# A change to a kernel

A Trainium2 kernel in Tile for eight cores. Each change is traced through the code before it is run; then its result is given, and at the end why.

## The inputs

From the reference program:

~~~python
kernel_name = 'mk_macaron_d1_jaxref_r4_98a085'
_drawn_inputs = setup_float32
def setup_float32(seed: int=0):
    np.random.seed(seed)
    _w = jnp.asarray
    def _L0_attn_setup():
        import jax, jax.numpy as jnp
        import numpy as np
        B, T = (4, 512)
        D_MODEL = 256
        N_HEADS = 8
        HEAD_DIM = 64
        KV_LRANK = 64
        def _orthogonalize_per_head(w):
            chunks = w.reshape(N_HEADS, HEAD_DIM, D_MODEL)
            def ns(m):
                A = m @ m.T
                Bm = 1.5 * jnp.eye(HEAD_DIM, dtype=m.dtype) - 0.5 * A
                return Bm @ m
            return jax.vmap(ns)(chunks).reshape(w.shape)
        key = jax.random.key(0)
        ks = jax.random.split(key, 6)
        def lin(k, out_dim, in_dim):
            bound = 1.0 / np.sqrt(in_dim)
            return jax.random.uniform(k, (out_dim, in_dim), jnp.float32, -bound, bound)
        Wq = _orthogonalize_per_head(lin(ks[0], N_HEADS * HEAD_DIM, D_MODEL))
        return {'x': jax.random.normal(ks[1], (B, T, D_MODEL), jnp.float32), 'Wq': Wq, 'Wkv_down': lin(ks[2], KV_LRANK, D_MODEL), 'Wk_up': lin(ks[3], N_HEADS * HEAD_DIM, KV_LRANK), 'Wv_up': lin(ks[4], N_HEADS * HEAD_DIM, KV_LRANK), 'Wo': lin(ks[5], D_MODEL, N_HEADS * HEAD_DIM)}
    _L0_attn_in = _L0_attn_setup()
    def _L0_ffn_setup():
        import jax, jax.numpy as jnp
        import numpy as np
        B, S, H, I, E = (2, 1024, 256, 128, 8)
        key = jax.random.key(0)
        ks = jax.random.split(key, 5)
        scale_h = 1.0 / np.sqrt(H)
        scale_i = 1.0 / np.sqrt(I)
        return {'hidden_states': jax.random.normal(ks[0], (B, S, H), dtype=jnp.float32), 'gate_w': jax.random.normal(ks[1], (E, H), dtype=jnp.float32) * scale_h, 'w_gate': jax.random.normal(ks[2], (E, I, H), dtype=jnp.float32) * scale_h, 'w_up': jax.random.normal(ks[3], (E, I, H), dtype=jnp.float32) * scale_h, 'w_down': jax.random.normal(ks[4], (E, H, I), dtype=jnp.float32) * scale_i}
    _L0_ffn_in = _L0_ffn_setup()
    _d = {'L0_attn_x': _L0_attn_in['x'], 'L0_attn_Wq': _L0_attn_in['Wq'], 'L0_attn_Wkv_down': _L0_attn_in['Wkv_down'], 'L0_attn_Wk_up': _L0_attn_in['Wk_up'], 'L0_attn_Wv_up': _L0_attn_in['Wv_up'], 'L0_attn_Wo': _L0_attn_in['Wo'], 'L0_ffn_gate_w': _L0_ffn_in['gate_w'], 'L0_ffn_w_gate': _L0_ffn_in['w_gate'], 'L0_ffn_w_up': _L0_ffn_in['w_up'], 'L0_ffn_w_down': _L0_ffn_in['w_down']}
    _x0 = _d['L0_attn_x']
    _d['L0_attn_x'] = jax.random.normal(jax.random.fold_in(jax.random.key(0), 1), (4, 1024, 256), dtype=_x0.dtype)
    del _x0
    return _d
def setup_float32(seed=0):
    import zlib
    import numpy as np
    out = dict(_drawn_inputs(seed))
    spreads = {}
    factors = {'L0_attn_Wq': 3.989,
     'L0_attn_Wkv_down': 4.05,
     'L0_attn_Wk_up': 3.821,
     'L0_attn_Wv_up': 3.5,
     'L0_attn_Wo': 3.448}
    for name, (base, spread) in spreads.items():
        noise = np.random.default_rng([zlib.crc32(name.encode()), seed]).standard_normal(out[name].shape)
        drawn = base * np.exp(spread * noise) if base else spread * noise
        out[name] = jnp.asarray(drawn.astype(out[name].dtype))
    for name, factor in factors.items():
        out[name] = (out[name] * factor).astype(out[name].dtype)
    return out
def setup_inputs():
    return {k: jnp.asarray(v).astype(jnp.bfloat16) for k, v in setup_float32(0).items()}
~~~

## The kernel

This version passes the check below.

~~~python
import contextlib
import concourse.bass as bass
import concourse.tile as tile
from concourse import mybir
from concourse.libnrt import PhysicalAddress, get_dma_mask_from_physical, logical_to_physical_core_id
from concourse.masks import make_identity
F32 = mybir.dt.float32
BF = mybir.dt.bfloat16
HF = mybir.dt.float16
ALU = mybir.AluOpType
ACT = mybir.ActivationFunctionType
AX = mybir.AxisListType
ENG = mybir.EngineType
T = 4
D = 256
E = 8
SHIFT = 60.0
def _core(arm, rank):
    logical = arm.logical - arm.logical % 8 + rank
    phys = logical_to_physical_core_id(logical, arm.node_id_4)
    pa = PhysicalAddress.from_phys(phys, node_id=arm.node_id_4)
    return pa, get_dma_mask_from_physical(arm.pa.phys, phys)
def kernel(tc, ins, outs):
    nc = tc.nc
    v, s, g, pe = nc.vector, nc.scalar, nc.gpsimd, nc.tensor
    out = outs[0]
    x_d = ins["L0_attn_x"][:, :, :].flatten_outer_dims()
    with contextlib.ExitStack() as st:
        const = st.enter_context(tc.tile_pool(name="const", bufs=1))
        work = st.enter_context(tc.tile_pool(name="work", bufs=2))
        ps = st.enter_context(tc.tile_pool(name="ps", bufs=2, space=bass.MemoryType.PSUM))
        def bank(tag, name, shape, dt=F32):
            return ps.tile(list(shape), dt, name=name, tag=tag, bufs={"S": 3, "gut": 2}.get(tag, 1))
        x_sb = const.tile([128, T, D], BF, name="x_sb")
        x_v = x_d.rearrange("(p t) d -> p t d", t=T)
        wg_sb = const.tile([128, E, D], BF, name="wg_sb")
        wu_sb = const.tile([128, E, D], BF, name="wu_sb")
        gw_sb = const.tile([8, D], BF, name="gw_sb")
        wg_v = ins["L0_ffn_w_gate"][:, :, :].rearrange("e i d -> i e d")
        wu_v = ins["L0_ffn_w_up"][:, :, :].rearrange("e i d -> i e d")
        nc.sync.dma_start(out=x_sb[:, 0:2], in_=x_v[:, 0:2])
        nc.scalar.dma_start(out=x_sb[:, 2:4], in_=x_v[:, 2:4])
        nc.sync.dma_start(out=gw_sb[:], in_=ins["L0_ffn_gate_w"][:, :])
        nc.scalar.dma_start(out=wu_sb[:, 0:4], in_=wu_v[:, 0:4])
        nc.sync.dma_start(out=wg_sb[:, 0:4], in_=wg_v[:, 0:4])
        nc.scalar.dma_start(out=wu_sb[:, 4:8], in_=wu_v[:, 4:8])
        nc.sync.dma_start(out=wg_sb[:, 4:8], in_=wg_v[:, 4:8])
        wd_sb = const.tile([128, E, 2, 128], BF, name="wd_sb")
        nc.sync.dma_start(out=wd_sb[:], in_=ins["L0_ffn_w_down"][:, :, :].rearrange("e (h a) i -> h e a i", a=2))
        wkv_sb = const.tile([64, D], BF, name="wkv_sb")
        nc.sync.dma_start(out=wkv_sb[:], in_=ins["L0_attn_Wkv_down"][:, :])
        wq_sb = const.tile([128, 4, D], BF, name="wq_sb")
        nc.sync.dma_start(out=wq_sb[:], in_=ins["L0_attn_Wq"][:, :].rearrange("(j o) d -> o j d", o=128))
        warm = const.tile([128, 512], HF, name="warm")
        v.memset(warm[:], 1.0)
        idh = const.tile([128, 128], HF, name="idh")
        idb = const.tile([128, 128], BF, name="idb")
        make_identity(nc, idh[:])
        make_identity(nc, idb[:])
        mhalf = const.tile([128, T], F32, name="mhalf")
        g.memset(mhalf[:], -0.5)
        em8 = const.tile([128, E], F32, name="em8")
        g.iota(em8[:], pattern=[[1, E]], base=-E, channel_multiplier=0, allow_small_or_imprecise_dtypes=True)
        ones_h = warm[:, 0:128]
        bias_c = const.tile([128, 1], F32, name="bias_c")
        g.memset(bias_c[:], -SHIFT)
        wk_bd = const.tile([128, 4, 128], BF, name="wk_bd")
        wv_bd = const.tile([128, 4, 128], BF, name="wv_bd")
        g.memset(wk_bd[:], 0.0)
        g.memset(wv_bd[:], 0.0)
        for w_bd, nm in ((wk_bd, "L0_attn_Wk_up"), (wv_bd, "L0_attn_Wv_up")):
            src = ins[nm][:, :].rearrange("(j two o) r -> two o j r", two=2, o=64)
            for a in range(2):
                nc.sync.dma_start(out=w_bd[a * 64:(a + 1) * 64, :, a * 64:(a + 1) * 64], in_=src[a])
        wo_sb = const.tile([128, 2, 512], BF, name="wo_sb")
        nc.sync.dma_start(out=wo_sb[:], in_=ins["L0_attn_Wo"][:, :].rearrange("(a m) o -> m a o", a=2))
        CW = 256 + 2 * 66
        mine = const.tile([128, 2, CW], HF, name="mine")
        peer = const.tile([128, 2, CW], HF, name="peer")
        def latT(kv, kt):
            return kv[:, kt // 2, (kt % 2) * 128:(kt % 2 + 1) * 128]
        def ltok(kv, kt):
            o = 256 + (kt % 2) * 66
            return kv[:, kt // 2, o:o + 65]
        def ltoks(c):
            return mine[:, c, 256:].rearrange("p (t r) -> p t r", t=2)
        for c in range(2):
            g.memset(ltoks(c)[:, :, 64:66], 1.0)
        gath = const.tile([128, 8, T, D], BF, name="gath")
        osb = const.tile([128, T, D], BF, name="osb")
        cctx = tc.collective(replica_groups=[list(range(8))], shared_outs=[peer[:], gath[:]], sems=5)
        cc = st.enter_context(cctx)
        s.preload_act_table(ACT.Silu)
        pw = bank("S", "pw", [128, 512])
        for _ in range(9):
            pe.matmul(pw[:], lhsT=ones_h, rhs=warm[:], start=True, stop=True)
        def layernorm(src, n, nm, tag="misc", ev=None):
            stats = work.tile([128, n, 6], F32, name="stats" + nm)
            mv = work.tile([128, n, 2], F32, name="mv" + nm)
            vpe = work.tile([128, n], F32, name="vpe" + nm)
            rstd = work.tile([128, n], F32, name="rstd" + nm)
            xn = work.tile([128, n, D], HF, name="xn" + nm)
            for t in range(n):
                v.bn_stats(stats[:, t, :], src(t))
            for t in range(n):
                v.bn_aggr(mv[:, t, :], stats[:, t, :])
            v.tensor_scalar_add(vpe[:], mv[:, :, 1], 1e-5)
            g.tensor_tensor(out=rstd[:], in0=vpe[:], in1=mhalf[:, :n], op=ALU.pow)
            for t in range(n):
                v.tensor_scalar(out=xn[:, t, :], in0=src(t), scalar1=mv[:, t, 0:1], scalar2=rstd[:, t:t + 1],
                                op0=ALU.subtract, op1=ALU.mult)
            pt = bank(tag, "pt_x", [128, 2, n, 128], HF)
            for t in range(n):
                for c in range(2):
                    last = pe.transpose(pt[:, c, t, :], xn[:, t, c * 128:(c + 1) * 128], idh[:])
            xnT = work.tile([128, 2, n, 128], HF, name="xnT" + nm)
            (ev or v.tensor_copy)(xnT[:], pt[:])
            return xn, xnT, last
        def route(xn, xnT, n, nm, tag="misc", out=None):
            pl = bank(tag, "pl", [128, n, E])
            for t in range(n):
                for c in range(2):
                    pe.matmul(pl[:, t, :], lhsT=xnT[:, c, t, :], rhs=gwT[:, c, :], start=(c == 0), stop=(c == 1))
            mx = work.tile([128, n], F32, name="mx" + nm)
            v.tensor_reduce(out=mx[:], in_=pl[:], axis=AX.X, op=ALU.max)
            th = work.tile([128, n], F32, name="th" + nm)
            with tc.high_priority():
                s.activation(th[:], mx[:], ACT.Tanh, scale=0.5)
            eq = work.tile([128, n, E], F32, name="eq" + nm)
            v.tensor_tensor(out=eq[:], in0=pl[:], in1=mx[:].unsqueeze(2).to_broadcast([128, n, E]), op=ALU.is_equal)
            v.tensor_tensor(out=eq[:], in0=eq[:], in1=em8[:].unsqueeze(1).to_broadcast([128, n, E]), op=ALU.mult)
            rw = work.tile([128, n], F32, name="rw" + nm)
            v.tensor_scalar(out=rw[:], in0=th[:], scalar1=0.5, scalar2=0.5, op0=ALU.mult, op1=ALU.add)
            drw = work.tile([128, n, 128], HF, name="drw" + nm)
            for t in range(n):
                v.tensor_scalar_mul(drw[:, t, :], idh[:], rw[:, t:t + 1])
            px = bank(tag, "px", [128, 2, n, 128])
            for c in range(2):
                for t in range(n):
                    pe.matmul(px[:, c, t, :], lhsT=xn[:, t, c * 128:(c + 1) * 128], rhs=drw[:, t, :], start=True, stop=True)
            xsT = out[0] if out else work.tile([128, 2, n * 128], HF, name="xsT" + nm)
            v.tensor_copy(xsT if out else xsT[:], px[:].rearrange("p c t q -> p c (t q)"))
            sel = work.tile([128, n], F32, name="sel" + nm)
            v.tensor_reduce(out=sel[:], in_=eq[:], axis=AX.X, op=ALU.min)
            dsel = work.tile([128, n, 128], HF, name="dsel" + nm)
            for t in range(n):
                v.tensor_scalar_mul(dsel[:, t, :], idh[:], sel[:, t:t + 1])
            psel = bank(tag, "psel", [128, n * 128])
            pe.matmul(psel[:], lhsT=ones_h, rhs=dsel[:].rearrange("p t q -> p (t q)"), start=True, stop=True)
            selb = out[1] if out else work.tile([128, n * 128], BF, name="selb" + nm)
            with tc.high_priority():
                s.copy(selb if out else selb[:], psel[:])
            return xsT, selb
        def gate_up(pg, pu, e, xsT):
            for w, p in ((wgT, pg), (wuT, pu)):
                for c in range(2):
                    pe.matmul(p, lhsT=w[:, c, e, :], rhs=xsT[:, c, :], start=(c == 0), stop=(c == 1))
        class Experts:
            def __init__(self, xsT, selb, n, m, nm, tag, mul, silu=False, ytag="py"):
                self.xsT, self.selb, self.n, self.m, self.nm, self.tag, self.mul, self.silu = xsT, selb, n, m, nm, tag, mul, silu
                self.steps, self.ytag = E // m, ytag
                self.h = {}
            def act(self, i):
                n, m, q, nm = self.n, self.m, self.n * 128, self.nm
                gu = bank(self.tag, "gu", [128, 2, m * q])
                for k in range(m):
                    gate_up(gu[:, 0, k * q:(k + 1) * q], gu[:, 1, k * q:(k + 1) * q], i * m + k, self.xsT)
                th = work.tile([128, m * q], BF, name="th" + nm)
                with tc.high_priority():
                    self.last = s.activation(th[:], gu[:, 0, :], ACT.Silu if self.silu else ACT.Tanh,
                                             scale=1.0 if self.silu else 0.5)
                um = work.tile([128, m, q], BF, name="um" + nm)
                for k in range(m):
                    v.scalar_tensor_tensor(out=um[:, k, :], in0=self.selb, scalar=float(i * m + k - E),
                                           in1=gu[:, 1, k * q:(k + 1) * q], op0=ALU.is_equal, op1=ALU.mult)
                ga = th
                if not self.silu:
                    ga = work.tile([128, m * q], BF, name="ga" + nm)
                    v.scalar_tensor_tensor(out=ga[:], in0=th[:], scalar=1.0, in1=gu[:, 0, :], op0=ALU.add, op1=ALU.mult)
                self.h[i] = h = work.tile([128, m * q], BF, name="h" + nm, bufs=4)
                eng = self.mul[i] if isinstance(self.mul, (list, tuple)) else self.mul
                eng.tensor_tensor(out=h[:], in0=um[:].rearrange("p i q -> p (i q)"), in1=ga[:], op=ALU.mult)
            def down(self, i):
                n, m, q = self.n, self.m, self.n * 128
                if i == 0:
                    self.py = bank(self.ytag, "py", [128, n, D])
                for k in range(m):
                    for t in range(n):
                        pe.matmul(self.py[:, t, :], lhsT=self.h[i][:, k * q + t * 128:k * q + (t + 1) * 128],
                                  rhs=wdT[:, i * m + k].rearrange("p a m -> p (a m)"),
                                  start=(i == 0 and k == 0 and t == 0), stop=(i == self.steps - 1 and k == m - 1),
                                  skip_group_check=True)
            def run(self, lo=0, hi=None):
                for i in range(lo, self.steps if hi is None else hi):
                    self.act(i)
                    if i:
                        self.down(i - 1)
                if hi is None:
                    self.down(self.steps - 1)
        def ffn_out(py, dst, src, n, k=0.25):
            for t in range(n):
                v.scalar_tensor_tensor(out=dst(t).rearrange("p (m a) -> p a m", a=2),
                                       in0=py[:, t, :].rearrange("p (a m) -> p a m", a=2), scalar=k,
                                       in1=src(t).rearrange("p (m a) -> p a m", a=2), op0=ALU.mult, op1=ALU.add)
        def tiles(buf, t0):
            return lambda t: buf[:, t0 + t, :]
        gwT = const.tile([128, 2, E], BF, name="gwT")
        pt = bank("gut", "pt_gw", [128, 2, E], BF)
        for c in range(2):
            pe.transpose(pt[:, c, :], gw_sb[:, c * 128:(c + 1) * 128], idb[:8, :8])
        s.copy(gwT[:], pt[:])
        wgT = const.tile([128, 2, E, 128], BF, name="wgT")
        wuT = const.tile([128, 2, E, 128], BF, name="wuT")
        wdT = const.tile([128, E, 2, 128], BF, name="wdT")
        def gu_weights(half):
            for dst, srct in ((wuT, wu_sb), (wgT, wg_sb)):
                pt = bank("S", "pt_w", [128, 2, 4, 128], BF)
                for e in range(4):
                    for c in range(2):
                        pe.transpose(pt[:, c, e, :], srct[:, 4 * half + e, c * 128:(c + 1) * 128], idb[:])
                for c in range(2):
                    s.copy(dst[:, c, 4 * half:4 * half + 4, :], pt[:, c])
        def d_weights(half):
            pt = bank("pc", "pt_wd", [128, 4, 2, 128], BF)
            for e in range(4):
                for a in range(2):
                    pe.transpose(pt[:, e, a, :], wd_sb[:, half * 4 + e, a, :], idb[:])
            (s.copy, v.tensor_copy)[half](wdT[:, half * 4:half * 4 + 4], pt[:])
        r1 = []
        xn, xnT, last_t = layernorm(tiles(x_sb, 0), 2, "a")
        r1.append(route(xn, xnT, 2, "a"))
        with tc.issue_after(last_t.ins):
            gu_weights(0)
        xn, xnT, _ = layernorm(tiles(x_sb, 2), 2, "a", "gut")
        r1.append(route(xn, xnT, 2, "a", "gut"))
        with tc.issue_after(last_t.ins):
            gu_weights(1)
            d_weights(0)
            d_weights(1)
        x1 = const.tile([128, T, D], F32, name="x1")
        qbd = const.tile([128, T, 4, 2, 128], HF, name="qbd")
        def project(c):
            ev = (s.copy, v.tensor_copy)[c]
            hn, hT, _ = layernorm(tiles(x1, 2 * c), 2, "a", "misc", ev)
            hTf = hT[:].rearrange("p c t q -> p c (t q)")
            pk = bank("gut", "pk", [128, 256])
            for cc2 in range(2):
                pe.matmul(pk[:], lhsT=wkvT[:, cc2].rearrange("p a r -> p (a r)"), rhs=hTf[:, cc2, :],
                          start=(cc2 == 0), stop=(cc2 == 1))
            ev(mine[:, c, 0:256], pk[:])
            pkt = bank("gut", "pkt", [128, 2, 64])
            for t in range(2):
                for cc2 in range(2):
                    pe.matmul(pkt[:, t, :], lhsT=hT[:, cc2, t, :], rhs=wkvT[:, cc2, 0, :], start=(cc2 == 0), stop=(cc2 == 1))
            ev(ltoks(c)[:, :, 0:64], pkt[:])
            for jj in range(2):
                pq = bank("gut", "pq", [128, 2, 2, 128])
                for i in range(2):
                    for cc2 in range(2):
                        pe.matmul(pq[:, i].rearrange("p t q -> p (t q)"), lhsT=m_sb[:, cc2, 2 * jj + i, :], rhs=hTf[:, cc2, :],
                                  start=(cc2 == 0), stop=(cc2 == 1))
                for a in range(2):
                    (s.copy, v.tensor_copy)[a](
                        qbd[a * 64:(a + 1) * 64, 2 * c:2 * c + 2, 2 * jj:2 * jj + 2, a, :].rearrange("p t i q -> p i t q"),
                        pq[a * 64:(a + 1) * 64])
        for a in range(2):
            v.memset(qbd[(1 - a) * 64:(2 - a) * 64, :, :, a, :], 0.0)
        wkvT = const.tile([128, 2, 2, 64], HF, name="wkvT")
        m_sb = const.tile([128, 2, 4, 128], HF, name="m_sb")
        fa = Experts(r1[0][0], r1[0][1][:], 2, 1, "e1", "S", v, True)
        fb = Experts(r1[1][0], r1[1][1][:], 2, 1, "e1", "S", (v, v, g, g, v, v, v, v), True)
        fa.run()
        ffn_out(fa.py, tiles(x1, 0), tiles(x_sb, 0), 2, 0.5)
        pt = bank("gut", "pt_kv", [128, 2, 64], BF)
        for c in range(2):
            pe.transpose(pt[:, c, :], wkv_sb[:, c * 128:(c + 1) * 128], idb[:64, :64])
        for a in range(2):
            s.copy(wkvT[:, :, a, :], pt[:])
        for c in range(2):
            pm = bank("gut", "pm", [128, 4, 128])
            for j in range(4):
                pe.matmul(pm[:, j, :], lhsT=wq_sb[:, j, c * 128:(c + 1) * 128], rhs=wk_bd[:, j, :], start=True, stop=True)
            s.mul(m_sb[:, c], pm[:], 0.125)
        project(0)
        fb.run(0, 6)
        def send(i, c):
            for arm in tc.SwitchCoreId([ENG.Pool]):
                pa, mask = _core(arm, (arm.logical % 8) ^ 1)
                cc.remote_dma(peer[:, c], mine[:, c], remote_sem=cc.sems[i], pid=pa.pnc, routing_id=pa.rid,
                              dma_engine_mask=mask)
        ctxn = const.tile([128, T, 4, 128], HF, name="ctxn")
        recs = const.tile([128, T, 2, 2, 2], F32, name="recs")
        x2 = const.tile([128, T, D], F32, name="x2")
        class Group:
            def __init__(self, t, kv, combos):
                self.t, self.kv, self.combos = t, kv, combos
                sc = bank("S", "sc", [128, 2, 256])
                for i, (j, kt) in enumerate(combos):
                    pe.matmul(sc[:, i, :], lhsT=latT(kv, kt), rhs=qbd[:, t, j].rearrange("p a q -> p (a q)"),
                              start=True, stop=True)
                self.p = work.tile([128, 2, 2, 128], BF, name="p_sb", bufs=24)
                self.exp = s.activation(self.p[:].rearrange("p i a q -> p i (a q)"), sc[:], ACT.Exp, bias=-SHIFT)
        def reduce(t, jp, groups):
            pc = bank("pc", "pc", [128, 2, 2, 65])
            for n, gr in enumerate(groups):
                for i, (j, kt) in enumerate(gr.combos):
                    for a in range(2):
                        pe.matmul(pc[:, j % 2, a, :], lhsT=gr.p[:, i, a, :], rhs=ltok(gr.kv, kt),
                                  start=(n == 0 and i == 0 and a == 0), stop=(n == len(groups) - 1), skip_group_check=True)
            rec = recs[:, t, jp]
            v.reciprocal(rec, pc[:, :, :, 64])
            v.tensor_tensor(out=ctxn[:, t, 2 * jp:2 * jp + 2, :].rearrange("p j (a r) -> p j a r", a=2),
                            in0=pc[:, :, :, 0:64], in1=rec.unsqueeze(3).to_broadcast([128, 2, 2, 64]), op=ALU.mult)
        def quarter(t, kv, jp, c):
            return [Group(t, kv, [(j, 2 * c), (j, 2 * c + 1)]) for j in (2 * jp, 2 * jp + 1)]
        send(0, 0)
        fb.run(6)
        with tc.issue_after(fb.last.ins):
            s.preload_act_table(ACT.Exp)
        ffn_out(fb.py, tiles(x1, 2), tiles(x_sb, 2), 2, 0.5)
        project(1)
        cc.wait_inc(cc.sems[0], 16, acquire=[peer[:, 0]])
        early = {}
        for kv in (mine, peer):
            for t in range(2):
                for jp in range(2):
                    early.setdefault((t, jp), []).extend(quarter(t, kv, jp, 0))
        send(1, 1)
        cc.wait_inc(cc.sems[1], 16, acquire=[peer[:, 1]])
        woT = const.tile([128, 4, 256], BF, name="woT")
        pt = bank("gut", "pt_wo", [128, 4, 256], BF)
        for j in range(4):
            for a in range(2):
                pe.transpose(pt[:, j, a * 128:(a + 1) * 128], wo_sb[:, a, j * 128:(j + 1) * 128], idb[:])
        v.tensor_copy(woT[:], pt[:])
        w2 = const.tile([128, 4, 256], HF, name="w2")
        for k in range(2):
            pm = bank("gut", "pw2", [128, 2, 256])
            for jj in range(2):
                j = 2 * k + jj
                pe.matmul(pm[:, jj, :], lhsT=wv_bd[:, j, :], rhs=woT[:, j, :], start=True, stop=True)
            v.tensor_copy(w2[:, 2 * k:2 * k + 2], pm[:])
        for t in range(2):
            for kv in (mine, peer):
                for jp in range(2):
                    early[t, jp].extend(quarter(t, kv, jp, 1))
            for jp in range(2):
                reduce(t, jp, early[t, jp])
        def at2(buf, t):
            sl = buf[:, t:t + 1] if isinstance(t, int) else buf[:, bass.ds(t, 1)]
            return sl.rearrange("p o d -> p (o d)") if len(buf.shape) == 3 else sl.rearrange("p o j r -> p (o j r)")
        def out_proj(t):
            ct = at2(ctxn, t)
            pt = bank("misc", "pt_c", [128, 4, 128], HF)
            for j in range(4):
                pe.transpose(pt[:, j, :], ct[:, j * 128:(j + 1) * 128], idh[:])
            ctT = work.tile([128, 4, 128], HF, name="ctT")
            v.tensor_copy(ctT[:], pt[:])
            po = bank("misc", "po", [128, 256])
            for j in range(4):
                pe.matmul(po[:], lhsT=ctT[:, j, :], rhs=w2[:, j, :], start=(j == 0), stop=(j == 3))
            v.tensor_tensor(out=at2(x2, t), in0=po[:], in1=at2(x1, t), op=ALU.add)
        xs_all = const.tile([128, T, 2, 128], HF, name="xs_all")
        sb_all = const.tile([128, T, 128], BF, name="sb_all")
        xn_all = const.tile([128, T, D], HF, name="xn_all")
        def norm2(t):
            xt = at2(x2, t)
            stats = work.tile([128, 6], F32, name="statsb")
            mv = work.tile([128, 2], F32, name="mvb")
            vpe = work.tile([128, 1], F32, name="vpeb")
            rstd = work.tile([128, 1], F32, name="rstdb")
            v.bn_stats(stats[:], xt)
            v.bn_aggr(mv[:], stats[:])
            v.tensor_scalar_add(vpe[:], mv[:, 1:2], 1e-5)
            g.tensor_tensor(out=rstd[:], in0=vpe[:], in1=mhalf[:, 0:1], op=ALU.pow)
            v.tensor_scalar(out=at2(xn_all, t), in0=xt, scalar1=mv[:, 0:1], scalar2=rstd[:], op0=ALU.subtract, op1=ALU.mult)
        def route2(t):
            xn = at2(xn_all, t)
            pt = bank("misc", "pt_x", [128, 2, 128], HF)
            for c in range(2):
                pe.transpose(pt[:, c, :], xn[:, c * 128:(c + 1) * 128], idh[:])
            xnT = work.tile([128, 2, 128], HF, name="xnTb")
            v.tensor_copy(xnT[:], pt[:])
            pl = bank("misc", "pl", [128, E])
            for c in range(2):
                pe.matmul(pl[:], lhsT=xnT[:, c, :], rhs=gwT[:, c, :], start=(c == 0), stop=(c == 1))
            mx = work.tile([128, 1], F32, name="mxb")
            v.tensor_reduce(out=mx[:], in_=pl[:], axis=AX.X, op=ALU.max)
            th = work.tile([128, 1], F32, name="thb")
            s.activation(th[:], mx[:], ACT.Tanh, scale=0.5)
            eq = work.tile([128, E], F32, name="eqb")
            v.scalar_tensor_tensor(out=eq[:], in0=pl[:], scalar=mx[:], in1=em8[:], op0=ALU.is_equal, op1=ALU.mult)
            sel = work.tile([128, 1], F32, name="selb")
            v.tensor_reduce(out=sel[:], in_=eq[:], axis=AX.X, op=ALU.min)
            dsel = work.tile([128, 128], HF, name="dselb")
            v.tensor_scalar_mul(dsel[:], idh[:], sel[:])
            rw = work.tile([128, 1], F32, name="rwb")
            v.tensor_scalar(out=rw[:], in0=th[:], scalar1=0.5, scalar2=0.5, op0=ALU.mult, op1=ALU.add)
            drw = work.tile([128, 128], HF, name="drwb")
            v.tensor_scalar_mul(drw[:], idh[:], rw[:])
            px = bank("misc", "px", [128, 3, 128])
            pe.matmul(px[:, 2, :], lhsT=ones_h, rhs=dsel[:], start=True, stop=True)
            for c in range(2):
                pe.matmul(px[:, c, :], lhsT=xn[:, c * 128:(c + 1) * 128], rhs=drw[:], start=True, stop=True)
            s.copy(at2(sb_all, t), px[:, 2, :])
            v.tensor_copy(at2(xs_all, t), px[:, 0:2, :].rearrange("p c q -> p (c q)"))
        def ffn2(t, tag, silu=False, mul=g, ytag="py"):
            f2 = Experts(at2(xs_all, t).rearrange("p (c q) -> p c q", c=2), at2(sb_all, t), 1, 2, "e2" + tag, tag, mul, silu, ytag)
            f2.t = t
            return f2
        def fin2(f2):
            ffn_out(f2.py, lambda _: at2(osb, f2.t), lambda _: at2(x2, f2.t), 1, 0.5 if f2.silu else 0.25)
        def chain(t):
            with tc.high_priority():
                out_proj(t)
                if t < T - 1:
                    norm2(t)
                    route2(t)
        def attention(t):
            for jp in range(2):
                gs = [gr for c in range(2) for kv in (mine, peer) for gr in quarter(t, kv, jp, c)]
                reduce(t, jp, gs)
            return gs[-1].exp
        chain(0)
        chain(1)
        attention(2)
        chain(2)
        f2 = ffn2(0, "gut")
        f2.run()
        fin2(f2)
        last_exp = attention(3)
        chain(3)
        ok = work.tile([128, T * 8], F32, name="ok")
        rf = recs[:].rearrange("p t i j a -> p (t i j a)")
        v.tensor_scalar(out=ok[:], in0=rf, scalar1=2.0 ** -100, scalar2=None, op0=ALU.is_ge)
        v.scalar_tensor_tensor(out=ok[:], in0=rf, scalar=2.0 ** 100, in1=ok[:], op0=ALU.is_le, op1=ALU.mult)
        okm = work.tile([128, 1], HF, name="okm")
        v.tensor_reduce(out=okm[:], in_=ok[:], axis=AX.X, op=ALU.min)
        pf = bank("pc", "pf", [1, 1])
        pe.matmul(pf[:], lhsT=okm[:], rhs=ones_h[:, 0:1], start=True, stop=True)
        flag = const.tile([1, 1], mybir.dt.int32, name="flag")
        v.tensor_copy(flag[:], pf[:])
        with tc.issue_after(last_exp.ins):
            with tc.high_priority():
                s.preload_act_table(ACT.Silu)
        def exact():
            qf = qbd[:].rearrange("p t j a q -> p (t j a) q")
            cf = ctxn[:].rearrange("p t j (a r) -> p (t j a) r", a=2)
            with tc.For_i(0, T) as t:
                with tc.For_i(0, 8) as j:
                    i = t * 8 + j
                    sp = []
                    mxs = work.tile([128, 2], F32, name="mxs")
                    for h, kv in enumerate((mine, peer)):
                        sq = bank("S", "sq", [128, 2, 256])
                        for c in range(2):
                            pe.matmul(sq[:, c, :], lhsT=qf[:, bass.ds(i, 1), :].rearrange("p o q -> p (o q)"),
                                      rhs=kv[:, c, 0:256], start=True, stop=True)
                        v.tensor_reduce(out=mxs[:, h:h + 1], in_=sq[:].rearrange("p c k -> p (c k)"), axis=AX.X, op=ALU.max)
                        sp.append(sq)
                    nm = work.tile([128, 1], F32, name="nmx")
                    v.tensor_reduce(out=nm[:], in_=mxs[:], axis=AX.X, op=ALU.max, negate=True)
                    pt = bank("gut", "pt_p", [128, 8, 128], BF)
                    for h in range(2):
                        pq = work.tile([128, 512], BF, name="pq_sb")
                        s.activation(pq[:], sp[h][:].rearrange("p c k -> p (c k)"), ACT.Exp, bias=nm[:])
                        for k in range(4):
                            pe.transpose(pt[:, 4 * h + k, :], pq[:, k * 128:(k + 1) * 128], idb[:])
                    pT = work.tile([128, 8, 128], BF, name="pT_sb")
                    v.tensor_copy(pT[:], pt[:])
                    po = bank("pc", "pcx", [128, 65])
                    for k in range(8):
                        pe.matmul(po[:], lhsT=pT[:, k, :], rhs=ltok((mine, peer)[k // 4], k % 4), start=(k == 0), stop=(k == 7))
                    rc = work.tile([128, 1], F32, name="rcx")
                    v.reciprocal(rc[:], po[:, 64:65])
                    v.tensor_scalar(out=cf[:, bass.ds(i, 1), :].rearrange("p o r -> p (o r)"),
                                    in0=po[:, 0:64], scalar1=rc[:], scalar2=None, op0=ALU.mult)
                out_proj(t)
                norm2(t)
                route2(t)
                f2 = ffn2(t, "gut", True)
                f2.run()
                fin2(f2)
        count = nc.values_load(flag[0:1, 0:1], min_val=0, max_val=128)
        with tc.If(count < 128):
            exact()
        of = out[:, :, :].flatten_outer_dims().rearrange("(r p t) d -> r p t d", r=8, t=T)
        def gather(i, lo, hi):
            for arm in tc.SwitchCoreId([ENG.Pool, ENG.SP]):
                r = arm.logical % 8
                if r == 0:
                    nc.sync.dma_start(out=of[0][:, lo:hi], in_=osb[:, lo:hi])
                    n = sum(get_dma_mask_from_physical(_core(arm, q)[0].phys, arm.pa.phys).bit_count() for q in range(1, 8))
                    cc.wait_inc(cc.sems[2 + i], n, acquire=[gath[:, :, lo:hi]])
                    for q in range(1, 8, 2):
                        q2 = min(q + 2, 8)
                        nc.sync.dma_start(out=of[q:q2, :, lo:hi].rearrange("r p t d -> p r t d"), in_=gath[:, q:q2, lo:hi])
                else:
                    pa, mask = _core(arm, 0)
                    cc.remote_dma(gath[:, r, lo:hi], osb[:, lo:hi], remote_sem=cc.sems[2 + i], pid=pa.pnc,
                                  routing_id=pa.rid, dma_engine_mask=mask)
        with tc.high_priority():
            norm2(3)
            route2(3)
        f1 = ffn2(1, "gut", True, (v, g, v, g))
        f1.run()
        fin2(f1)
        gather(0, 0, 2)
        f2 = ffn2(2, "S", True, (g, v, g, v), "pc")
        f2.run()
        fin2(f2)
        f3 = ffn2(3, "gut", True, v)
        f3.run(0, 2)
        gather(1, 2, 3)
        f3.run(2)
        fin2(f3)
        gather(2, 3, 4)
def input_shard_spec():
    return {"L0_attn_x": (("core_a", "core_b"), "hbm", None)}
~~~

## The check

Each version is built for the chip and then run in the instruction-level simulator with its race detector on. The run must end, and the outputs must be finite and agree with the reference within bounds. A version can fail by a data race, a semaphore race, a deadlock, NaN or inf, wrong values, a read of memory that it has not written, or a refusal by the build. The simulator fills memory that was never written with NaN and refuses most reads of bytes that still belong to an earlier tile. Tile gives a tile its slot at its first write; tiles of one tag take their slots in the order in which the code first writes them, while other ready work may be reordered; a deadlock over slots is found when the kernel is built. The race detector takes semaphore waits and drains, with what follows from them, as order. Queue order serves between TensorE's matmuls and transposes, except in the row-tile case below; on another engine it does not order a compute instruction's write after an earlier compute instruction's read, whatever the distance. It also counts as data races, when nothing orders them, two engines on one PSUM bank and 32-partition quadrant, reads included; two matmuls from different row tiles of one tiling mode into one bank and quadrant; and two Pool instructions in which different Q7 cores both read or both write the same 16 partitions, the cores being counted from each operand's start partition. A wait on an engine's compute instruction covers its earlier compute instructions. Most reads of SBUF or PSUM bytes last written under another tensor's name are refused, padding included.

## Change 1, to the kernel above

~~~diff
--- before.py
+++ after.py
@@ -87,8 +87,11 @@
         for c in range(2):
             g.memset(ltoks(c)[:, :, 64:66], 1.0)
         gath = const.tile([128, 8, T, D], BF, name="gath")
+        redo = const.tile([128, 8, T, D], BF, name="redo")
         osb = const.tile([128, T, D], BF, name="osb")
-        cctx = tc.collective(replica_groups=[list(range(8))], shared_outs=[peer[:], gath[:]], sems=5)
+        okm = const.tile([128, 1], HF, name="okm")
+        oks = const.tile([128, 8, 1], HF, name="oks")
+        cctx = tc.collective(replica_groups=[list(range(8))], shared_outs=[peer[:], gath[:], redo[:], oks[:]], sems=8)
         cc = st.enter_context(cctx)
         s.preload_act_table(ACT.Silu)
         pw = bank("S", "pw", [128, 512])
@@ -346,6 +349,21 @@
                     early[t, jp].extend(quarter(t, kv, jp, 1))
             for jp in range(2):
                 reduce(t, jp, early[t, jp])
+        of = out[:, :, :].flatten_outer_dims().rearrange("(r p t) d -> r p t d", r=8, t=T)
+        def gather(i, lo, hi, buf=gath):
+            for arm in tc.SwitchCoreId([ENG.Pool, ENG.SP]):
+                r = arm.logical % 8
+                if r == 0:
+                    nc.sync.dma_start(out=of[0][:, lo:hi], in_=osb[:, lo:hi])
+                    n = sum(get_dma_mask_from_physical(_core(arm, q)[0].phys, arm.pa.phys).bit_count() for q in range(1, 8))
+                    cc.wait_inc(cc.sems[2 + i], n, acquire=[buf[:, :, lo:hi]])
+                    for q in range(1, 8, 2):
+                        q2 = min(q + 2, 8)
+                        nc.sync.dma_start(out=of[q:q2, :, lo:hi].rearrange("r p t d -> p r t d"), in_=buf[:, q:q2, lo:hi])
+                else:
+                    pa, mask = _core(arm, 0)
+                    cc.remote_dma(buf[:, r, lo:hi], osb[:, lo:hi], remote_sem=cc.sems[2 + i], pid=pa.pnc,
+                                  routing_id=pa.rid, dma_engine_mask=mask)
         def at2(buf, t):
             sl = buf[:, t:t + 1] if isinstance(t, int) else buf[:, bass.ds(t, 1)]
             return sl.rearrange("p o d -> p (o d)") if len(buf.shape) == 3 else sl.rearrange("p o j r -> p (o j r)")
@@ -428,18 +446,15 @@
         f2 = ffn2(0, "gut")
         f2.run()
         fin2(f2)
+        gather(0, 0, 1)
         last_exp = attention(3)
         chain(3)
         ok = work.tile([128, T * 8], F32, name="ok")
         rf = recs[:].rearrange("p t i j a -> p (t i j a)")
         v.tensor_scalar(out=ok[:], in0=rf, scalar1=2.0 ** -100, scalar2=None, op0=ALU.is_ge)
         v.scalar_tensor_tensor(out=ok[:], in0=rf, scalar=2.0 ** 100, in1=ok[:], op0=ALU.is_le, op1=ALU.mult)
-        okm = work.tile([128, 1], HF, name="okm")
         v.tensor_reduce(out=okm[:], in_=ok[:], axis=AX.X, op=ALU.min)
-        pf = bank("pc", "pf", [1, 1])
-        pe.matmul(pf[:], lhsT=okm[:], rhs=ones_h[:, 0:1], start=True, stop=True)
-        flag = const.tile([1, 1], mybir.dt.int32, name="flag")
-        v.tensor_copy(flag[:], pf[:])
+        cc.remote_dma_broadcast_einops(oks[:], okm[:], remote_sem=cc.sems[6], repeat="R p f -> S p R f")
         with tc.issue_after(last_exp.ins):
             with tc.high_priority():
                 s.preload_act_table(ACT.Silu)
@@ -481,39 +496,31 @@
                 f2 = ffn2(t, "gut", True)
                 f2.run()
                 fin2(f2)
-        count = nc.values_load(flag[0:1, 0:1], min_val=0, max_val=128)
-        with tc.If(count < 128):
+        with tc.issue_after(last_exp.ins):
+            f1 = ffn2(1, "gut", True, (v, g, v, g))
+            f1.run()
+            fin2(f1)
+            f2 = ffn2(2, "S", True, v, "pc")
+            f2.run(0, 2)
+            gather(1, 1, 2)
+            f2.run(2)
+            fin2(f2)
+            f3 = ffn2(3, "gut", True, v)
+            f3.run(0, 2)
+            gather(2, 2, 3)
+            f3.run(2)
+            fin2(f3)
+        gather(3, 3, 4)
+        cc.wait_inc(cc.sems[6], 16, acquire=[oks[:]])
+        pf = bank("misc", "pf", [1, 8])
+        pe.matmul(pf[:], lhsT=ones_h[:, 0:1], rhs=oks[:].rearrange("p r f -> p (r f)"), start=True, stop=True)
+        flag = const.tile([1, 1], mybir.dt.int32, name="flag")
+        sm = const.tile([1, 1], F32, name="sm")
+        v.tensor_reduce(out=sm[:], in_=pf[:], axis=AX.X, op=ALU.add)
+        v.tensor_copy(flag[:], sm[:])
+        count = nc.values_load(flag[0:1, 0:1], min_val=0, max_val=1024)
+        with tc.If(count < 1024):
             exact()
-        of = out[:, :, :].flatten_outer_dims().rearrange("(r p t) d -> r p t d", r=8, t=T)
-        def gather(i, lo, hi):
-            for arm in tc.SwitchCoreId([ENG.Pool, ENG.SP]):
-                r = arm.logical % 8
-                if r == 0:
-                    nc.sync.dma_start(out=of[0][:, lo:hi], in_=osb[:, lo:hi])
-                    n = sum(get_dma_mask_from_physical(_core(arm, q)[0].phys, arm.pa.phys).bit_count() for q in range(1, 8))
-                    cc.wait_inc(cc.sems[2 + i], n, acquire=[gath[:, :, lo:hi]])
-                    for q in range(1, 8, 2):
-                        q2 = min(q + 2, 8)
-                        nc.sync.dma_start(out=of[q:q2, :, lo:hi].rearrange("r p t d -> p r t d"), in_=gath[:, q:q2, lo:hi])
-                else:
-                    pa, mask = _core(arm, 0)
-                    cc.remote_dma(gath[:, r, lo:hi], osb[:, lo:hi], remote_sem=cc.sems[2 + i], pid=pa.pnc,
-                                  routing_id=pa.rid, dma_engine_mask=mask)
-        with tc.high_priority():
-            norm2(3)
-            route2(3)
-        f1 = ffn2(1, "gut", True, (v, g, v, g))
-        f1.run()
-        fin2(f1)
-        gather(0, 0, 2)
-        f2 = ffn2(2, "S", True, (g, v, g, v), "pc")
-        f2.run()
-        fin2(f2)
-        f3 = ffn2(3, "gut", True, v)
-        f3.run(0, 2)
-        gather(1, 2, 3)
-        f3.run(2)
-        fin2(f3)
-        gather(2, 3, 4)
+            gather(5, 0, T, redo)
 def input_shard_spec():
     return {"L0_attn_x": (("core_a", "core_b"), "hbm", None)}
~~~

### Trace

1. The diff, in order.
- Setup hunk: adds `redo` [128, 8, T, D] BF, moves `okm` to `const`, adds `oks` [128, 8, 1] HF, lists `redo` and `oks` in `shared_outs`, and raises `sems` from 5 to 8.
- Hunk after the early reduces: `of` and `gather` move up, and `gather` gains a `buf` argument.
- Hunk after `fin2(f2)` of tile 0: adds `gather(0, 0, 1)`. The local count matmul, `pf` and `flag` go; a broadcast of `okm` into `oks` on `cc.sems[6]` arrives.
- Last hunk: `f1`, `f2`, `f3` and their gathers move in front of the branch. The wait on `cc.sems[6]`, a [1, 8] sum and the limit 1024 follow, and the branch gains `gather(5, 0, T, redo)`. The old tail goes, including the block `norm2(3)`, `route2(3)`.

2. Space. `redo` takes 8*4*256*2 = 16384 bytes per partition; `oks`, `okm`, `sm` and `flag` are tiny. Among the largest `const` tiles are `gath` at 16384, `qbd` at 8192 and the weight tiles `wg_sb`, `wu_sb`, `wd_sb`, `wgT`, `wuT` and `wdT` at 4096 each. The 24 `p_sb` slots take 24*1024 = 24576. These are well short of about 208 KiB, so the growth is no concern.

3. Semaphore indices. `send` uses 0 and 1. `gather` uses 2 + i: i = 0, 1, 2, 3 give 2, 3, 4, 5; the broadcast uses 6; i = 5 gives 7. Eight exist, indices 0 to 7, and none is shared.

4. Gather ranges and their producers. The four calls cover [0,1), [1,2), [2,3), [3,4), so all four tiles are sent. `gather(0, 0, 1)` follows `fin2` for tile 0. `gather(1, 1, 2)` follows `fin2(f1)`, `gather(2, 2, 3)` follows `fin2(f2)`, and `gather(3, 3, 4)` follows `fin2(f3)`. Each send reads an `osb` slice after its writer in the code. Does core 0's wait on peers close a cycle? A peer reaches its own gather without waiting on core 0 beyond the two K/V exchanges, which were sent earlier, and the collective's ready signals. No cycle appears.

5. The branch. Each `okm` value is 0 or 1, the ones matmul sums 128 partitions into eight columns, and `tensor_reduce` adds the eight. A clean run gives 8*128 = 1024, exact in fp32. `count < 1024` is then false. `pf` is written by the matmul before `v.tensor_reduce` reads it, and takes a `misc` bank. The reduction's one PSUM input is legal for VectorE, and `sm` is written before the copy into `flag`. The count of 16 for `oks` depends on how many increments the broadcast posts, and the lines that decide it are not printed.

6. The removed block. The old tail had
`with tc.high_priority():`
`    norm2(3)`
`    route2(3)`
after the branch and before `f1`. Does something else now do this work for tile 3? The unchanged `chain` reads
`out_proj(t)`
`if t < T - 1:`
`    norm2(t)`
`    route2(t)`
With T = 4 the guard is t < 3. `chain(0)`, `chain(1)` and `chain(2)` run all three calls. `chain(3)` tests 3 < 3, which is false, and runs only `out_proj(3)`. No hunk touches `chain`: the hunk offsets are +3 after the first and +3+15 = +18 at the third (428 to 446), so no unprinted line was added between them.

7. Writers of tile 3's routing buffers. `xn_all` is written only in `norm2` by `out=at2(xn_all, t)`. `sb_all` and `xs_all` are written only in `route2` by `s.copy(at2(sb_all, t), px[:, 2, :])` and `v.tensor_copy(at2(xs_all, t), ...)`. On the main path t takes 0, 1, 2, so `xs_all[:, 0:3]` and `sb_all[:, 0:3]` are written and index 3 is not. Both tiles come from `const` and no memset covers them. The remaining call sites are inside `exact()`, whose instructions now come after `f3` in the code and sit in the `If`; the branch cannot supply earlier bytes.

8. Readers. `ffn2(3, "gut", True, v)` builds `Experts(at2(xs_all, 3)..., at2(sb_all, 3), ...)`. `f3.run(0, 2)` calls `act(0)`, then `act(1)` and `down(0)`. In `act(0)`, m = 2 and q = 128; `gate_up` issues `pe.matmul(p, lhsT=w[:, c, e, :], rhs=xsT[:, c, :], ...)` for e = 0, where `xsT[:, c, :]` is a slice of `xs_all[:, 3]`. These 512 bytes per partition have no writer on any core. `in0=self.selb` in the `um` step then reads the 256 bytes of `sb_all[:, 3]`, also unwritten.

9. Could the slice be filled through another tile's name or a remote write? `shared_outs` holds `peer`, `gath`, `redo`, `oks`; none is `xs_all`. Each `const` tile has its own tag, by its name, with `bufs=1`, so no earlier tile of that tag left values. The memory is never written and holds the NaN fill. Tile has given the slot already through tiles 0 to 2, and the read has no earlier writer of its slice to wait for.

10. Does masking hide the values? A NaN `selb` compares unequal, which gives 0, but `op1=ALU.mult` multiplies that by `gu`, which comes from the unwritten `xsT`. NaN would pass through `um`, `h`, `py` and `osb[:, 3]`. The first event is still the matmul's read of the unwritten slice.

11. Other neighbours. `f2` now uses `v` for its multiplies and `f1` keeps (v, g, v, g); `h` is SBUF, so both engines are legal. `with tc.issue_after(last_exp.ins)` adds edges only on ScalarE, where `last_exp` precedes them.

12. Weighing. The unwritten `xs_all[:, 3]` and `sb_all[:, 3]` are certain on every schedule and every core, before the branch and the final gather. The broadcast count is only unproved. The forecast is a read of never-written memory at `f3`'s first gate matmul, with NaN as its consequence.

Verdict before the run: it reads memory that it has not written, or goes out of bounds (chance of passing: 3 in 100).

### Result

The version read memory that it had not written, or went out of bounds.

~~~text
concourse.bass_interp.WorkerFailure: Worker process crashed during simulation: 1 (exit code 1), 2 (exit code 1), 3 (exit code 1), 4 (exit code 1), 5 (exit code 1), 6 (exit code 1), 7 (exit code 1), 8 (exit code 1)
Worker 1 raised RuntimeError: Attempt to read data for sbuf tensor xs_all_2026 (id: 164) accessed memory that's uninitialized
(The other workers' errors are in this exception's `raised`, and on stderr.)
~~~

## Trying a fix

Steps 6 to 8 found this fault: worker 1's "xs_all_2026 (id: 164)" is `xs_all`, whose tile 3 slice `f3` reads after the change deleted `norm2(3)` and `route2(3)`. Restoring both before `f1` also writes `xn_all[:, 3]` and `sb_all[:, 3]`.

~~~diff
--- before.py
+++ after.py
@@ -497,4 +497,7 @@
                 f2.run()
                 fin2(f2)
+        with tc.high_priority():
+            norm2(3)
+            route2(3)
         with tc.issue_after(last_exp.ins):
             f1 = ffn2(1, "gut", True, (v, g, v, g))
~~~

`chain(3)` supplies `x2[:, 3]`; the restored calls then fill every tile 3 input that `f3` reads. Their three `misc` banks come in turn before `pf`, with no new constant memory. The new risks lie past the crash: the broadcast count of 16, the early gathers and the gather inside the branch have not run to their end. Two increments from each of eight senders support 16, so passing is likely. Chance of passing: 80 in 100.

The patched version passed the check.

The run confirms that the two restored calls close the read, and that the count and the four gathers in front of the branch hold as simulated; the patched version was not run on a chip. It does not show whether the branch, and so `gather(5, 0, T, redo)`, was taken. The patch cures the fault and gives up no part of the change. Dropping the guard `if t < T - 1:` in `chain` is another place to mend.

## Why change 1 failed

A slice of a tile that no remote write fills must be written before its first reader in the code; most reads of it are refused otherwise. Here that write belongs to the last iteration, which `chain` leaves out by its guard.

In the passing kernel the guard was harmless, because the tail ran both calls for tile 3 before building `f3`.

A chip would be harmed too (not run): the experts of tile 3 would work on whatever bytes lay in SBUF, and rows of the output would be wrong.

The trace in hindsight. The forecast was right. Steps 6 to 8 decided it.

Step 4's "A peer reaches its own gather without waiting on core 0 beyond the two K/V exchanges" holds, the collective's ready signals apart, for the four calls that the step counts, but the step leaves out `gather(5, 0, T, redo)`. `cc.wait_inc(cc.sems[6], 16, acquire=[oks[:]])` executes nothing by itself: it makes the later read of `oks`, the matmul into `pf`, wait for pushes from all eight cores, core 0 included. A peer's `gather(5, 0, T, redo)` stands in the branch on that sum and so lies behind it. The pushes of `okm` stand behind `gather(0, 0, 1)` and need none of the later gathers, so no cycle follows from this.

Step 5 left the 16 open as not printed. This `repeat=` push, into the SBUF tile `oks`, adds 2 per sender, and 8 * 2 = 16, so the count holds; the patched version passed with it.

To carry over. When a change deletes a tail block that did the last iteration's work, look for a guard such as `if t < T - 1:` that skips that iteration elsewhere, and check that some code, in that loop or helper or outside it, still does the work before the first reader.
